# A change to a kernel

A Trainium2 kernel in Tile for eight cores. Each change is traced through the code before it is run; then its result is given, and at the end why.

## The inputs

From the reference program:

~~~python
kernel_name = 'mk_hybrid_d1_jaxref_r8_0e1078'
~~~

The reference program's inputs, by name, type and shape, before any split over the cores:

~~~text
L0_attn_a_x: bfloat16 [16, 256, 128]
L0_attn_a_Wqkv: bfloat16 [384, 128]
L0_attn_a_bqkv: bfloat16 [384]
L0_attn_a_Wproj: bfloat16 [128, 128]
L0_attn_a_bproj: bfloat16 [128]
L0_attn_a_qn_w: bfloat16 [8]
L0_attn_a_kn_w: bfloat16 [8]
L0_attn_b_Wq: bfloat16 [128, 128]
L0_attn_b_Wk: bfloat16 [128, 128]
L0_attn_b_Wv: bfloat16 [128, 128]
L0_attn_b_Wo: bfloat16 [128, 128]
L0_attn_b_lambda_q1: bfloat16 [8]
L0_attn_b_lambda_k1: bfloat16 [8]
L0_attn_b_lambda_q2: bfloat16 [8]
L0_attn_b_lambda_k2: bfloat16 [8]
L0_ffn_gate_w: bfloat16 [8, 128]
L0_ffn_w1: bfloat16 [8, 128, 128]
L0_ffn_w2: bfloat16 [8, 128, 128]
L0_ffn_w3: bfloat16 [8, 128, 128]
L0_ffn_w1s: bfloat16 [1, 128, 128]
L0_ffn_w2s: bfloat16 [1, 128, 128]
L0_ffn_w3s: bfloat16 [1, 128, 128]
~~~

## The kernel

This version passes the check below. Parts that the changes do not touch are left out, as marked.

~~~python
import contextlib
import heapq
import math
import numpy as np
import ml_dtypes
from concourse import mybir
import concourse.bass as bass
F32 = mybir.dt.float32
BF16 = mybir.dt.bfloat16
AF = mybir.ActivationFunctionType
OP = mybir.AluOpType
AX = mybir.AxisListType
LAMBDA_INIT = 0.8 - 0.6 * math.exp(-0.3 * 1)
P = 128
def input_shard_spec():
    return {"L0_attn_a_x": (("core_a", "core_b", "hbm"), None, None)}
def _rope_tables():
    T, d = 256, 8
    inv_freq = 1.0 / 10000.0 ** (np.arange(0, d, 2, dtype=np.float64) / d)
    pos = np.concatenate([np.arange(0, T, 2), np.arange(1, T, 2)]).astype(np.float64)
    freqs = np.repeat(pos[:, None] * inv_freq[None, :], 2, axis=-1)
    sv = (np.arange(0, d, 2, dtype=np.float64) + 0.4 * d) / (1.4 * d)
    power = (pos - T // 2) / 512.0
    scale = sv[None, :] ** power[:, None]
    scale = np.concatenate([scale, scale], axis=-1)
    sc = d ** -0.5
    cq, sq = np.cos(freqs) * scale * sc, np.sin(freqs) * scale * sc
    ck, sk = np.cos(freqs) / scale, np.sin(freqs) / scale
    tile = lambda a: np.tile(a.T, (16, 1))
    c = np.concatenate([tile(cq), tile(ck)], axis=1)
    s = np.concatenate([tile(sq), tile(sk)], axis=1)
    return np.concatenate([c, s], axis=1).astype(np.float32)
def bc_(ap, dim, n):
    sh = list(ap.shape)
    sh[dim] = n
    return ap.broadcast_to(sh)
def dv(n):
    return 0.067 + 0.00104 * n
def dv2(n):
    return 0.068 + 0.00052 * n
def ac(n, sbuf=False, aps=0):
    return (0.093 if sbuf else 0.051) + 0.000833 * n + 0.093 * aps
def pe(n):
    return 0.0006 * n
ALPHA = 1.0
N_WARM, WARM0 = 50, 0.4
SLOTS = {"h": 8, "S": 3, "pv": 1, "E": 16}
REC_LO, REC_HI = math.exp(-60.0), math.exp(60.0)
LAT = {"T": 0.195, "A": 0.17, "D": 0.15, "P": 0.15}
SAME = {"T": 0.0, "A": 0.143, "D": 0.127, "P": 0.106}
STAGE = [""]
PRIO = {"prep_a1": -20.0}
ORDER = """
0T 1T 2T 3T 4T 5T 6T 7T 8T 9T 10T 11T 12T 13T 14T 15T 16T 17T 78D 18T 50D 19T 20T 79D 21T 51D 22T 80A 23T 24T 52A 25T 85T 81A 53A 82D 58T 59T 100D 57T
63T 102D 60A 101D 83T 54D 26T 27T 103D 84D 28T 55T 104A 29T 86T 56D 105A 30T 64T 106D 87A 31T 32T 108D 33T 34T 35T 65A 107T 36T 37T 88D 38T 109T 39T
40T 41T 42T 70D 110A 43T 44T 45T 46T 66D 47T 89A 48T 49T 111T 92D 112T 90A 61D 67A 115T 91D 116T 125A 113A 62D 117A 94T 93T 114D 129A 97A 136P 118D
98A 68A 95D 119A 69D 247T 120A 96D 121A 242T 99D 122D 237T 126D 71T 72T 124T 123T 77D 137T 138T 73D 127T 128T 248A 139D 130D 140P 131D 243A 314P 250T
394D 134D 238A 252T 135D 133D 76D 251A 75D 171T 74D 132P 253A 235T 172A 240T 254T 236A 156T 241A 166T 149P 239T 157A 150P 245T 151P 244T 167A 152P
168T 246A 158T 169A 173T 249T 159A 163T 255D 170T 174A 161T 256D 160T 164A 257T 175T 258D 402T 162A 259T 407T 260D 403A 141T 144T 165T 261D 410T 408A
176D 400T 262D 177D 142T 411A 263P 143T 405T 145D 264P 178T 401A 412T 179D 148P 180T 406A 267P 395T 181D 404T 413A 182D 397T 409T 146P 183D 396A 268T
184D 147P 414T 269D 315T 185P 398A 276T 277T 270T 332T 278A 279D 327T 316A 271D 188D 399T 280D 272A 189T 317T 415D 333A 281P 190D 274D 273D 191T 198T
416D 197T 328A 325T 275D 200D 417T 283T 199A 192D 326A 418D 286T 201D 320T 284D 193A 419T 329T 287D 318A 289T 202D 290T 194D 321A 195D 420D 297T 196D
292A 296T 421D 299D 204T 291A 207T 319T 205D 298A 330T 293D 322T 153A 331A 211T 154P 300D 210T 294P 323A 334T 208D 212A 324T 301D 218T 213A 155P 422D
335D 217T 423P 214D 303T 220A 424P 336D 219A 215D 427P 337T 304D 338A 221D 339T 428T 340D 429A 222P 305D 341D 430T 436T 437T 306D 431D 438A 342D 439D
432A 343D 440D 344P 433D 224T 441D 434D 307P 435D 347D 308P 443T 225D 348T 226D 446T 311P 444D 349A 227D 350T 356T 447D 449T 228P 358A 351D 312T 229P
360D 357T 352A 456T 313D 451A 359D 354D 457T 353D 361P 458A 232D 450T 355D 453D 459A 363T 366T 452A 460D 233T 234A 364D 454P 476T 367D 474T 370T 477D
369T 372A 377T 376T 475D 483T 371A 461D 379A 478P 373D 463T 378A 479P 498D 485A 374D 484A 482P 501T 380D 499T 502A 576P 514T 480D 381D 500A 506T 481D
383T 464D 515A 465D 507A 516T 466D 384D 503T 467D 517A 511T 385D 468P 509T 386D 512A 387D 504T 471D 388P 518T 510A 587T 472T 505A 391D 579T 473D 513T
588A 392T 508T 393D 577T 580A 519D 486T 520D 488T 578A 584T 487D 521P 589T 585A 581T 489D 522P 582T 590A 495T 592T 523D 492P 583A 490D 594T 524D 491D
591T 593A 732D 525P 586T 496D 595A 740T 497D 738T 741A 494D 735T 493D 596T 739A 748T 654P 597D 526D 736A 743T 598D 527T 742T 749A 528D 745T 529T 744A
599P 750T 530D 746A 600P 531D 733T 532D 751A 601D 667T 533P 747T 602D 534P 734A 672T 752T 603P 668A 662T 537D 737T 673A 670T 753D 538T 663A 655T 754D
539D 671A 665T 755D 604D 547T 540T 546T 656A 756P 657T 549D 541D 605T 674T 548A 757D 666A 660T 606D 758D 550D 607T 658A 759P 669T 551D 608D 661A 609D
659T 542A 610D 664T 611D 543D 544D 675D 612P 545D 676D 553T 760D 615P 556T 677D 554A 761T 810D 678D 811D 555P 616T 679D 617A 762D 680D 557D 763T 618T
624T 625T 764D 626A 566T 619D 627D 681P 620A 765D 559T 628D 568A 766D 622D 567T 621D 767D 629D 561A 623D 560T 570D 569A 631T 768P 682D 562A 634T 563D
571P 632A 683T 771D 684A 635D 772T 685T 564D 633P 773A 644T 686D 645T 646A 774T 780T 781T 687D 573T 775D 688D 782A 812P 689D 783A 648D 638T 776A 690P
637T 647A 778D 777D 640A 693D 649P 779D 784D 694T 639A 787T 574D 790T 785D 788D 695A 575P 702T 791D 696T 703T 793T 704A 697D 705A 641D 794T 698A 801T
795A 800T 700D 706D 642P 699D 803A 707D 701D 797D 796A 712T 709T 802A 713D 651T 798P 710D 804D 722T 715T 724A 716T 652D 805P 723T 717A 726D 725A 719D
653P 718A 807T 727D 720D 808D 729T 809P 730D 731P
"""
class PT:
    def __init__(self, pool, tag, shape, dt, name, takes=None):
        self.pool, self.tag, self.shape, self.dt, self.name = pool, tag, shape, dt, name
        self.tile = None
        self.takes = takes or (tag,)
        self.users = []
    def __call__(self):
        if self.tile is None:
            self.tile = self.pool.tile(self.shape, self.dt, name=self.name, tag=self.tag)
        return self.tile[:]
class Graph:
    def __init__(self, slots):
        self.ops, self.writers, self.slots = [], {}, slots
    def __call__(self, engs, fn, r=(), w=(), t0=0.0, bias=0.0, unless=None, kills=()):
        if isinstance(engs, tuple):
            engs = [engs]
        i = len(self.ops)
        preds = set()
        for k in r:
            preds.update(self.writers[k])
        for k in w:
            self.writers.setdefault(k, [])
            if isinstance(k, PT):
                preds.update(x for x in self.writers[k] if self.ops[x]["engs"][0][0] != engs[0][0])
            self.writers[k].append(i)
        for k in set(r) | set(w):
            if isinstance(k, PT):
                k.users.append(i)
        self.ops.append(dict(engs=engs, fn=fn, preds=preds, t0=t0, bias=bias, stage=STAGE[0], unless=unless, kills=list(kills), spare=False, optin=False, pts=[k for k in dict.fromkeys(list(r) + list(w)) if isinstance(k, PT)]))
        return i
    def schedule(self):
        ops = self.ops
        n = len(ops)
        succ = [[] for _ in range(n)]
        for i, o in enumerate(ops):
            for p in o["preds"]:
                succ[p].append(i)
        bl = [0.0] * n
        for i in range(n - 1, -1, -1):
            e, d = ops[i]["engs"][0]
            bl[i] = d + max((bl[s] + (SAME[e] if ops[s]["engs"][0][0] == e else LAT[e]) for s in succ[i]), default=0.0)
        prio = [bl[i] + ops[i]["bias"] for i in range(n)]
        npred = [len(o["preds"]) for o in ops]
        rdy = {e: [o["t0"] for o in ops] for e in "TADP"}
        avail = [i for i in range(n) if npred[i] == 0]
        free = {e: 0.0 for e in "TADP"}
        slot = {k: [0.0] * v for k, v in self.slots.items()}
        held, left, lock = {}, {}, {}
        order = []
        t = 0.0
        events = []
        while len(order) < n:
            progress = True
            while progress:
                progress = False
                for e in "ATDP":
                    if free[e] > t + 1e-9:
                        continue
                    best = None
                    for i in avail:
                        o = ops[i]
                        d = next((x[1] for x in o["engs"] if x[0] == e), None)
                        if d is None or rdy[e][i] > t + 1e-9:
                            continue
                        if any(p in lock and lock[p][0] != e and lock[p][1] > t + 1e-9 for p in o["pts"]):
                            continue
                        if o["engs"][0][0] != e:
                            pe_, pd_ = o["engs"][0]
                            back = 0.0
                            for x in avail:
                                if x != i and prio[x] > prio[i] and ops[x]["engs"][0][0] == pe_ and rdy[pe_][x] <= t + d:
                                    back += ops[x]["engs"][0][1]
                            if max(free[pe_], t) + back * ALPHA + pd_ <= t + d:
                                continue
                        if best is not None and prio[i] <= prio[best[0]]:
                            continue
                        need = {}
                        for p in o["pts"]:
                            if p not in held:
                                for k in p.takes:
                                    need[k] = need.get(k, 0) + 1
                        if any(sum(x <= t + 1e-9 for x in slot[k]) < c for k, c in need.items()):
                            continue
                        best = (i, d)
                    if best is None:
                        continue
                    i, d = best
                    o = ops[i]
                    avail.remove(i)
                    for p in o["pts"]:
                        if p.tag != "E":
                            lock[p] = (e, max(t + d + LAT[e], lock[p][1] if p in lock else 0.0))
                            heapq.heappush(events, lock[p][1])
                        if p not in held:
                            held[p] = [next(j for j, x in enumerate(slot[k]) if x <= t + 1e-9) for k in p.takes]
                            for k, j in zip(p.takes, held[p]):
                                slot[k][j] = 1e18
                            left[p] = [len(set(p.users)), 0.0]
                        left[p][0] -= 1
                        left[p][1] = max(left[p][1], t + d + 0.12)
                        if left[p][0] == 0:
                            for k, j in zip(p.takes, held[p]):
                                slot[k][j] = left[p][1]
                            heapq.heappush(events, left[p][1])
                    free[e] = t + d
                    heapq.heappush(events, t + d)
                    order.append((t, i, e))
                    for s in succ[i]:
                        for e2 in "TADP":
                            rdy[e2][s] = max(rdy[e2][s], t + d + (SAME[e] if e2 == e else LAT[e]))
                        npred[s] -= 1
                        if npred[s] == 0:
                            avail.append(s)
                            for e2 in "TADP":
                                heapq.heappush(events, rdy[e2][s])
                    progress = True
            if len(order) == n:
                break
            for i in avail:
                if ops[i]["t0"] > t:
                    heapq.heappush(events, ops[i]["t0"])
            while events and events[0] <= t + 1e-9:
                heapq.heappop(events)
            assert events, "no schedule"
            t = heapq.heappop(events)
        self.makespan = max(tt + dict(ops[i]["engs"])[e] for tt, i, e in order)
        return order
def kernel(tc, ins, outs):
    nc = tc.nc
    out = outs[0]
    ident_d = nc.inline_tensor(np.eye(P).astype(ml_dtypes.bfloat16), name="ident_c")
    rope_d = nc.inline_tensor(_rope_tables(), name="rope_c")
    m4 = np.repeat((np.arange(P)[:, None] // 8 % 4 == np.arange(4)[None, :]).astype(np.float32), P, axis=1)
    mask_d = nc.inline_tensor(m4.astype(ml_dtypes.bfloat16), name="mask_c")
    V = {"D": nc.vector, "P": nc.gpsimd}
    with contextlib.ExitStack() as stack, tc.sbuf_pool(name="const", bufs=1) as cp, \
         tc.sbuf_pool(name="pexp", bufs=16) as pp, \
         tc.psum_pool(name="ph", bufs=SLOTS["h"]) as ph:
        every = [cp.tile([P, 8, 256], BF16, name=f"every{i}") for i in range(2)]
        every_m = [cp.tile([P, 8, 256], BF16, name=f"every_m{i}") for i in range(2)]
        mine_m = [cp.tile([P, 256], BF16, name=f"mine_m{i}") for i in range(2)]
        okall = cp.tile([P, 8, 1], F32, name="okall")
        mine = [cp.tile([P, 256], BF16, name=f"mine{i}") for i in range(2)]
        cc = stack.enter_context(tc.collective(replica_groups=[list(range(8))], shared_outs=[e[:] for e in every + every_m] + [okall[:]], sems=7))
        xb = cp.tile([P, 4, P], BF16, name="xb")
        ident = cp.tile([P, P], BF16, name="ident")
        mask = cp.tile([P, 4, P], BF16, name="mask")
        wqkv_r = cp.tile([P, 3, P], BF16, name="wqkv_r")
        wsq_r = cp.tile([P, 5, P], BF16, name="wsq_r")
        gate_r = cp.tile([8, P], BF16, name="gate_r")
        w1 = cp.tile([P, 9, P], BF16, name="w1")
        w3 = cp.tile([P, 9, P], BF16, name="w3")
        w2 = cp.tile([P, 9, P], BF16, name="w2")
        brow = cp.tile([P, 384], BF16, name="brow")
        bpb = cp.tile([P, P], BF16, name="bpb")
        nw = cp.tile([P, 2], BF16, name="nw")
        lam4 = cp.tile([P, 4, 8], BF16, name="lam4")
        rope = cp.tile([P, 2, 512], F32, name="rope")
        nc.scalar.preload_act_table_set("natural_log_exp_and_others")
        x = ins["L0_attn_a_x"]
        kM = {(k, b): cp.tile([P, 4, 256], BF16, name=f"kM{k}{b}") for k in "ab" for b in range(2)}
        for b in range(2):
            nc.gpsimd.memset(kM["a", b][:], 0.0)
        zeros = cp.tile([P, P], BF16, name="zeros")
        nc.vector.memset(zeros[:], 0.0)
        nc.vector.memset(brow[:], 0.0)
        nc.sync.dma_start(out=xb[:, 0:2], in_=x[0].rearrange("(p t) d -> p t d", t=2))
        nc.scalar.dma_start(out=wqkv_r[:], in_=ins["L0_attn_a_Wqkv"].rearrange("(g p) d -> p g d", p=P))
        nc.sync.dma_start(out=ident[:], in_=ident_d[:, :])
        nc.scalar.dma_start(out=brow[0:1, :], in_=ins["L0_attn_a_bqkv"][:].unsqueeze(0))
        nc.sync.dma_start(out=xb[:, 2:4], in_=x[1].rearrange("(p t) d -> p t d", t=2))
        nc.scalar.dma_start(out=nw[:, 0:1], in_=ins["L0_attn_a_qn_w"][:].partition_broadcast(16).unsqueeze(2))
        nc.sync.dma_start(out=nw[:, 1:2], in_=ins["L0_attn_a_kn_w"][:].partition_broadcast(16).unsqueeze(2))
        nc.sync.dma_start(out=mask[:], in_=mask_d.rearrange("p (h q) -> p h q", h=4))
        nc.sync.dma_start(out=wsq_r[:, 0], in_=ins["L0_attn_a_Wproj"][:, :])
# ... lines 255 to 267 left out
        ARR = dict(x0=2.25, ident=3.3, wqkv=2.6, brow=3.2, nw=4.5, mask=4.2, x1=3.7, wproj=6.0, gate=6.0, bpb=6.0, w1s=7.0, w1=8.0, w3=9.0, w2=11.0, wb=12.0, lam=9.0, rope=13.0)
        eps5 = cp.tile([P, 1], F32, name="eps5")
        eps6 = cp.tile([P, 1], F32, name="eps6")
        nc.vector.memset(eps5[:], 1e-5)
        nc.vector.memset(eps6[:], 1e-6)
        ones_r = cp.tile([P, P], BF16, name="ones_r")
        nc.vector.memset(ones_r[:], 1.0)
        le0 = cp.tile([P, 1], F32, name="le0")
        mhalf = cp.tile([P, 32], F32, name="mhalf")
        nc.vector.memset(mhalf[:], -0.5)
        va = [cp.tile([P, 2, 16, 9], BF16, name=f"va{b}") for b in range(2)]
        vb = [cp.tile([P, 2, 16, 17], BF16, name=f"vb{b}") for b in range(2)]
# ... lines 280 to 285 left out
        wqkvT = cp.tile([P, 384], BF16, name="wqkvT")
        wpT = cp.tile([P, 136], BF16, name="wpT")
        wbT = cp.tile([P, 4, P], BF16, name="wbT")
        wrT = cp.tile([P, 2, P], BF16, name="wrT")
        maskg = cp.tile([P, 4, P], BF16, name="maskg")
        gwq = cp.tile([P, 1], F32, name="gwq")
        lam = cp.tile([P, 1], F32, name="lam")
        xbp = cp.tile([P, 4, P], F32, name="xbp")
        x1 = [cp.tile([P, P], F32, name=f"x1_{u}") for u in range(4)]
        x2 = [cp.tile([P, P], F32, name=f"x2_{u}") for u in range(4)]
        x3 = [cp.tile([P, P], F32, name=f"x3_{u}") for u in range(4)]
        xTb = [cp.tile([P, 256], BF16, name=f"xTb{b}") for b in range(2)]
        g = Graph(SLOTS)
        BIAS = [0.0]
        seen = {}
        G = [g]
        recs = cp.tile([P, 4, 2, 16], F32, name="recs")
        ok1 = cp.tile([P, 128], BF16, name="ok1")
        ok2 = cp.tile([P, 128], BF16, name="ok2")
        onec = cp.tile([P, 1], BF16, name="onec")
        nc.vector.memset(onec[:], 1.0)
        okc = cp.tile([P, 1], F32, name="okc")
        good = cp.tile([1, 1], mybir.dt.int32, name="good")
        def op(engs, fn, r=(), w=(), t0=0.0, unless=None):
            return G[0](engs, fn, r, w, t0, BIAS[0], unless)
        def either(i, j, k):
            G[0].ops[i]["kills"] = [k]
            G[0].ops[k]["kills"] = [i, j]
            G[0].ops[k]["spare"] = True
        def stage(name):
            BIAS[0] = PRIO.get(name, 0.0)
            STAGE[0] = name
        def T(u, shape, dt, name):
            k = (u, name)
            if k not in seen:
                seen[k] = cp.tile(shape, dt, name=name, tag=f"{name}_{u}")
            return seen[k]
        def H(shape, dt, name):
            return PT(ph, "h", shape, dt, name)
        def evac(n, dst, src, r, w):
            return op([("D", dv2(n)), ("A", ac(n))], lambda e: nc.vector.tensor_copy(dst, src()) if e == "D" else nc.scalar.copy(dst, src()), r=r, w=w)
        def transpose_block(srcs, dst, r, w, t0=0.0):
            n = len(srcs)
            ps = H([P, 512], BF16, "ps_w")
            for i, s in enumerate(srcs):
                op(("T", 0.1), lambda e, i=i, s=s: nc.tensor.transpose(ps()[:, i * P:i * P + s.shape[0]], s, ident[0:s.shape[0], 0:s.shape[0]]), w=[ps], t0=t0)
            wd = (n - 1) * P + srcs[-1].shape[0]
            evac(wd, dst, lambda: ps()[:, 0:wd], [ps], w)
        def setup_a():
            transpose_block([wqkv_r[:, i] for i in range(3)], wqkvT[:], (), ["wqkvT"], ARR["ident"])
            op(("D", 0.07), lambda e: nc.vector.scalar_tensor_tensor(out=gwq[:], in0=nw[:, 0:1], scalar=8.0 ** -0.5, in1=nw[:, 1:2], op0=OP.mult, op1=OP.mult), w=["gwq"], t0=ARR["nw"] + 1.5)
            op(("D", 0.2), lambda e: V[e].tensor_scalar(out=maskg[:].rearrange("p a b -> p (a b)"), in0=mask[:].rearrange("p a b -> p (a b)"), scalar1=gwq[:, 0:1], scalar2=None, op0=OP.mult), r=["gwq"], w=["maskg"], t0=ARR["mask"])
        def setup_p():
            op(("P", 1.105), lambda e: nc.gpsimd.tensor_tensor(out=xbp[:], in0=xb[:], in1=bc_(bpb[:].unsqueeze(1), 1, 4), op=OP.add), w=["xbp"], t0=ARR["bpb"] + 2)
            transpose_block([wsq_r[:, 0], gate_r[:, :]], wpT[:], (), ["wpT0"], ARR["gate"] + 4)
            op(("P", 0.16), lambda e: nc.gpsimd.tensor_scalar(out=wpT[:, P:P + 8], in0=wpT[:, P:P + 8], scalar1=-1.0, scalar2=0.0, op0=OP.mult, op1=OP.add), r=["wpT0"], w=["wpT"])
        def setup_b():
            transpose_block([wsq_r[:, 1 + i] for i in range(4)], wbT[:].rearrange("p a b -> p (a b)"), (), ["wbT0"], ARR["wb"] + 6)
            op(("P", 0.257), lambda e: nc.gpsimd.tensor_scalar(out=wbT[:, 3], in0=wbT[:, 3], scalar1=1.0 - LAMBDA_INIT, scalar2=0.0, op0=OP.mult, op1=OP.add), r=["wbT0"], w=["woT"])
            src = wbT[:, 0:2].rearrange("p a (c t) -> p a c t", t=2)
            dst = wrT[:].rearrange("p a (c t) -> p a c t", t=2)
            op(("P", 0.265), lambda e: nc.gpsimd.tensor_scalar(out=dst[:, :, :, 0], in0=src[:, :, :, 1], scalar1=-1.0, scalar2=0.0, op0=OP.mult, op1=OP.add), r=["wbT0"], w=["wrT"])
            op(("P", 0.24), lambda e: nc.gpsimd.tensor_copy(dst[:, :, :, 1], src[:, :, :, 0]), r=["wbT0"], w=["wrT"])
            lp = cp.tile([P, 2, 8], F32, name="lp")
            l4 = lam4[:].rearrange("p (a c) d -> p a c d", c=2)
            ls = cp.tile([P, 2], F32, name="ls")
            l4b = cp.tile([P, 2, 4], F32, name="l4b")
            l2b = cp.tile([P, 2, 2], F32, name="l2b")
            le = cp.tile([P, 2], F32, name="le")
            op(("P", 0.17), lambda e: nc.gpsimd.tensor_tensor(out=lp[:], in0=l4[:, :, 0], in1=l4[:, :, 1], op=OP.mult), w=["lp"], t0=ARR["lam"] + 5)
            op(("P", 0.16), lambda e: nc.gpsimd.tensor_tensor(out=l4b[:], in0=lp[:, :, 0:4], in1=lp[:, :, 4:8], op=OP.add), r=["lp"], w=["l4b"])
            op(("P", 0.15), lambda e: nc.gpsimd.tensor_tensor(out=l2b[:], in0=l4b[:, :, 0:2], in1=l4b[:, :, 2:4], op=OP.add), r=["l4b"], w=["l2b"])
            op(("P", 0.15), lambda e: nc.gpsimd.tensor_tensor(out=ls[:], in0=l2b[:, :, 0], in1=l2b[:, :, 1], op=OP.add), r=["l2b"], w=["ls"])
            op(("A", 0.095), lambda e: nc.scalar.activation(le[:], ls[:], AF.Exp), r=["ls"], w=["le"])
            op(("P", 0.15), lambda e: nc.gpsimd.tensor_tensor(out=lam[:], in0=le[:, 1:2], in1=le[:, 0:1], op=OP.subtract), r=["le"], w=["lam0"])
            op(("P", 0.17), lambda e: nc.gpsimd.tensor_scalar(out=lam[:], in0=lam[:], scalar1=-LAMBDA_INIT, scalar2=None, op0=OP.add), r=["lam0"], w=["lam"])
        def ln_T(k, u, src, rk, dstT, wk):
# ... lines 363 to 368 left out
            K = lambda s: (s, k, u)
            op(("D", 0.202), lambda e: nc.vector.bn_stats(st[:], src), r=[rk], w=[K("st")])
            op(("D", 0.075), lambda e: nc.vector.bn_aggr(mv[:], st[:]), r=[K("st")], w=[K("mv")])
            op([("D", 0.069), ("P", 0.175)], lambda e: V[e].tensor_scalar(out=ve[:], in0=mv[:, 1:2], scalar1=1e-5, scalar2=None, op0=OP.add), r=[K("mv")], w=[K("ve")])
            op(("P", 0.505), lambda e: nc.gpsimd.tensor_tensor(out=rs[:], in0=ve[:], in1=mhalf[:, 0:1], op=OP.pow), r=[K("ve")], w=[K("rs")])
            i = op(("D", 0.07), lambda e: nc.vector.scalar_tensor_tensor(out=nb[:], in0=mv[:, 0:1], scalar=-1.0, in1=rs[:], op0=OP.mult, op1=OP.mult), r=[K("rs")], w=[K("nb")])
            j = op(("A", 0.386), lambda e: nc.scalar.activation(xn[:], src, AF.Identity, scale=rs[:, 0:1], bias=nb[:, 0:1]), r=[K("nb")], w=[K("xn")])
            k_ = op([("D", 0.256), ("P", 0.77)], lambda e: V[e].tensor_scalar(out=xn[:], in0=src, scalar1=mv[:, 0:1], scalar2=rs[:, 0:1], op0=OP.subtract, op1=OP.mult), r=[K("rs")], w=[K("xn")])
# ... lines 377 to 381 left out
            op(("T", 0.08), lambda e: nc.tensor.transpose(pt(), xn[:], ident[:]), r=[K("xn")], w=[pt])
            evac(P, dstT, pt, [pt], [wk])
        def proj(k, u, at, rk, w, rw, resid, rr, dst, wk):
            pt = H([P, P], BF16, "pt2")
            aT = T(u, [P, P], BF16, "aT")
            op(("T", 0.08), lambda e: nc.tensor.transpose(pt(), at, ident[:]), r=[rk], w=[pt])
            evac(P, aT[:], pt, [pt], [("aT", k, u)])
            pr = H([P, P], F32, "pr")
            op(("T", 0.08), lambda e: nc.tensor.matmul(pr(), lhsT=aT[:], rhs=w, start=True, stop=True), r=[("aT", k, u), rw], w=[pr])
            op(("D", dv(P)), lambda e: nc.vector.tensor_tensor(out=dst, in0=pr(), in1=resid, op=OP.add), r=[pr, rr], w=[wk])
        def mask_q(k, u, qT, rq):
            if qT is None:
                return qa[0][u]
            qM = T(u, [P, 4, P], BF16, "qM" if (k, u // 2) != ("b", 0) else "qMb")
            op([("D", 0.335), ("P", 1.15)], lambda e: V[e].tensor_tensor(out=qM[:], in0=bc_(qT.unsqueeze(1), 1, 4), in1=mask[:], op=OP.mult), r=[rq], w=[("qM", k, u)], t0=ARR["mask"])
            return qM
        def attend(k, u, b, qT, rq, v, rv, width):
# ... lines 399 to 401 left out
            for hq in range(4):
                Es = []
                for kt in range(2):
                    S = PT(ph, "h", [P, 4, P], F32, "S", ("h", "S"))
                    E = PT(pp, "E", [P, 4, P], BF16, "E")
                    op(("T", 0.3), lambda e, S=S, hq=hq, kt=kt: nc.tensor.matmul(S().rearrange("p a b -> p (a b)"), lhsT=kM[k, b][:, hq, kt * P:(kt + 1) * P], rhs=qM[:].rearrange("p a b -> p (a b)"), start=True, stop=True), r=[("qM", k, u), ("kM", k, b, hq, kt)], w=[S])
                    op(("A", 0.478), lambda e, S=S, E=E: nc.scalar.activation(E(), S(), AF.Exp), r=[S], w=[E])
                    Es.append(E)
                def pvs(e, Es=Es, hq=hq):
                    for i in range(4):
                        for kt in range(2):
                            nc.tensor.matmul(pvv()[:, 4 * hq + i], lhsT=Es[kt]()[:, i], rhs=v[:, kt, 4 * hq + i], start=kt == 0, stop=kt == 1)
                op(("T", 0.22), pvs, r=Es + [rv], w=[pv])
            return pv, pvv
        def attend_max(k, u, b, qT, rq, v, rv, width):
# ... lines 417 to 420 left out
            for hp in range(8):
                S = H([P, 2, 256], F32, "Sm")
                E = PT(pp, "E", [P, 4, P], BF16, "E")
                ET = PT(pp, "E", [P, 4, P], BF16, "E")
# ... lines 425 to 441 left out
        def prep_a0():
            qMs = []
            for t in range(2):
                u = t
                K = lambda *a: a + ("b0", u)
# ... lines 447 to 456 left out
                op(("D", 0.223), lambda e, xn=xn, mv=mv, rsl=rsl, u=u: nc.vector.tensor_scalar(out=xn[:], in0=xb[:, u], scalar1=mv[:, 0:1], scalar2=rsl[:, 0:1], op0=OP.subtract, op1=OP.mult), r=[K("rsl")], w=[K("xn")])
                op(("T", 0.107), lambda e, xn=xn, pt0=pt0: nc.tensor.transpose(pt0(), xn[:], ident[:]), r=[K("xn")], w=[pt0], t0=ARR["ident"])
# ... lines 459 to 461 left out
                op(("T", 0.25), lambda e, pq=pq: nc.tensor.matmul(pq(), lhsT=ones_r[:], rhs=brow[:], start=True, stop=False), w=[pq, K("bq")], t0=ARR["brow"])
                op(("T", 0.25), lambda e, pq=pq, xT=xT: nc.tensor.matmul(pq(), lhsT=xT[:], rhs=wqkvT[:], start=False, stop=True), r=[K("xT"), K("bq"), "wqkvT"], w=[pq])
                op(("A", 0.264), lambda e, pq=pq, sq=sq: nc.scalar.activation(sq[:], pq()[:, 0:256], AF.Square), r=[pq], w=[K("sq")])
                op(("D", 0.335), lambda e, ms=ms, sq=sq: nc.vector.tensor_reduce(out=ms[:], in_=sq[:].rearrange("p (h d) -> p h d", d=8), axis=AX.X, op=OP.add), r=[K("sq")], w=[K("ms")])
                op(("A", 0.21), lambda e, rs=rs, ms=ms: nc.scalar.activation(rs[:], ms[:], AF.Ln, scale=0.125, bias=eps6[:, 0:1]), r=[K("ms")], w=[K("rs0"), "ln"])
                op(("A", 0.12), lambda e, rs=rs: nc.scalar.activation(rs[:], rs[:], AF.Exp, scale=-0.5), r=[K("rs0")], w=[K("rs")])
                op(("D", 0.335), lambda e, qk=qk, pq=pq, rs=rs: nc.vector.tensor_tensor(out=qk[:].rearrange("p (h d) -> p h d", d=8), in0=pq()[:, 0:256].rearrange("p (h d) -> p h d", d=8),
                   in1=bc_(rs[:].unsqueeze(2), 2, 8), op=OP.mult), r=[K("rs"), pq], w=[K("qk")])
# ... lines 470 to 477 left out
        def prep_a(b):
# ... lines 479 to 489 left out
            K = lambda *s: s + (tg,)
# ... lines 491 to 521 left out
                   in1=bc_(rs[:, 32 * t:32 * t + 32].unsqueeze(2), 2, 8), op=OP.mult), r=[K("rs", t), pqs[t]], w=[K("qk", t)])
                for i in range(2):
                    op(("T", 0.107), lambda e, t=t, i=i: nc.tensor.transpose(pt()[:, i, t * P:(t + 1) * P], qk[:, t, i * P:(i + 1) * P], ident[:]), r=[K("qk", t)], w=[pt])
                op(("A", 0.158), lambda e, t=t: nc.scalar.copy(va[b][:, t, :, 0:8], pqs[t]()[:, 256:384].rearrange("p (h d) -> p h d", d=8)), r=[pqs[t]], w=[("va", b)])
            op([("D", 0.258), ("A", 0.357)], lambda e: nc.vector.tensor_scalar(out=qT[:], in0=pt()[:, 0], scalar1=gwq[:, 0:1], scalar2=None, op0=OP.mult) if e == "D" else nc.scalar.mul(qT[:], pt()[:, 0], gwq[:, 0:1]), r=[pt, "gwq"], w=[("qT", "a", b)])
            op([("A", 0.264), ("D", 0.2)], lambda e: nc.scalar.copy(kT[:], pt()[:, 1]) if e == "A" else nc.vector.tensor_copy(kT[:], pt()[:, 1]), r=[pt], w=[("kT", "a", b)])
            for i in range(4):
                sl = slice(32 * i, 32 * i + 32)
                op([("D", 0.134), ("P", 0.4)], lambda e, i=i, sl=sl: V[e].tensor_copy(kM["a", b][sl, i], kT[sl, :]), r=[("kT", "a", b)], w=[("kM", "a", b, i, 0), ("kM", "a", b, i, 1)])
            return qT
        def ffn(k, u, xin, rx, dst, wk):
            K = lambda *s: s + (k, u)
            xT = T(u, [P, P], BF16, "xTf")
            ln_T(k, u, xin, rx, xT[:], K("xTf"))
            gg = T(u, [P, 9, P], BF16, "g")
            th = T(u, [P, 9, P], BF16, "th")
            h3 = T(u, [P, 9, P], BF16, "h3")
            uu = T(u, [P, 9, P], BF16, "uu")
            mx = T(u, [P, 8], F32, "mx")
            ex = T(u, [P, 8], F32, "ex")
            sm = T(u, [P, 1], F32, "sm")
            mk = T(u, [P, 8], F32, "mk")
            rc = T(u, [P, 1], F32, "rc")
            sc = T(u, [P, 8], BF16, "sc")
            xe = T(u, [P, 8, P], BF16, "xe")
            bs = T(u, [P, 8, P], BF16, "bs")
            lg = H([P, 8], F32, "lg")
            op(("T", 0.03), lambda e: nc.tensor.matmul(lg(), lhsT=xT[:], rhs=wpT[:, P:P + 8], start=True, stop=True), r=[K("xTf"), "wpT"], w=[lg])
            op(("D", 0.073), lambda e: nc.vector.max(mx[:], lg()), r=[lg], w=[K("mx")])
            op(("A", 0.244), lambda e: nc.scalar.activation(ex[:], lg(), AF.Exp, scale=-1.0, bias=mx[:, 7:8], accum_out=sm[:]), r=[lg, K("mx")], w=[K("ex")])
            op(("D", 0.138), lambda e: nc.vector.scalar_tensor_tensor(out=mk[:], in0=lg(), scalar=mx[:, 6:7], in1=ex[:], op0=OP.is_le, op1=OP.mult), r=[lg, K("ex")], w=[K("mk")])
            op(("D", 0.075), lambda e: nc.vector.reciprocal(rc[:], sm[:]), r=[K("ex")], w=[K("rc")])
            op(("D", 0.133), lambda e: nc.vector.tensor_scalar(out=sc[:], in0=mk[:], scalar1=rc[:, 0:1], scalar2=None, op0=OP.mult), r=[K("mk"), K("rc")], w=[K("sc")])
            def experts(e0, n, xin_of, rxe):
                ha, hb = H([P, 512], F32, "ha"), H([P, 512], F32, "hb")
                av, bv = (lambda: ha()[:, 0:n * P].rearrange("p (n b) -> p n b", n=n)), (lambda: hb()[:, 0:n * P].rearrange("p (n b) -> p n b", n=n))
                sl = slice(e0, e0 + n)
                for w, v, ps in ((w1, av, ha), (w3, bv, hb)):
                    def mms(e, w=w, v=v):
                        h = v()
                        for i in range(n):
                            nc.tensor.matmul(h[:, i], lhsT=w[:, e0 + i], rhs=xin_of(e0 + i), start=True, stop=True)
                    op(("T", 0.07 * n), mms, r=[rxe], w=[ps])
                op(("A", ac(P * n)), lambda e: nc.scalar.activation(th[:, sl], av(), AF.Tanh, scale=0.5), r=[ha, "table"], w=[K("th", e0)])
                i = op([("A", ac(P * n)), ("D", dv(P * n))], lambda e: nc.scalar.copy(h3[:, sl], bv()) if e == "A" else nc.vector.tensor_copy(h3[:, sl], bv()), r=[hb], w=[K("h3", e0)])
                op(("D", dv(P * n)), lambda e: nc.vector.scalar_tensor_tensor(out=uu[:, sl], in0=th[:, sl], scalar=1.0, in1=av(), op0=OP.add, op1=OP.mult), r=[ha, K("th", e0)], w=[K("uu", e0)])
                j = op([("P", 0.141 + 0.242 * n), ("D", 0.068 + 0.067 * n)], lambda e: V[e].tensor_tensor(out=gg[:, sl], in0=uu[:, sl], in1=h3[:, sl], op=OP.mult), r=[K("uu", e0), K("h3", e0)], w=[K("g")])
                k = op(("D", dv(P * n)), lambda e: nc.vector.tensor_tensor(out=gg[:, sl], in0=uu[:, sl], in1=bv(), op=OP.mult), r=[hb, K("uu", e0)], w=[K("g")])
                either(i, j, k)
            experts(8, 1, lambda e: xT[:], K("xTf"))
            for ep in range(2):
                bc = H([P, 4, P], BF16, "bc")
                def bcm(e, ep=ep, bc=bc):
                    for i in range(4):
                        nc.tensor.transpose(bc()[:, i], bc_(sc[:, 4 * ep + i:4 * ep + i + 1], 1, P), ident[:])
                op(("T", 0.32), bcm, r=[K("sc")], w=[bc])
                half = slice(4 * ep, 4 * ep + 4)
                def xe1(e, half=half, bc=bc):
                    if e == "D":
                        nc.vector.tensor_tensor(out=xe[:, half], in0=bc(), in1=bc_(xT[:].unsqueeze(1), 1, 4), op=OP.mult)
                    else:
                        nc.scalar.copy(bs[:, half], bc())
                i1 = op([("D", 0.335), ("A", 0.478)], xe1, r=[bc], w=[K("bs", ep)])
                op(("P", 1.11), lambda e, half=half: V[e].tensor_tensor(out=xe[:, half], in0=bs[:, half], in1=bc_(xT[:].unsqueeze(1), 1, 4), op=OP.mult), r=[K("bs", ep)], w=[K("xe", ep)], unless=i1)
            for ep in range(2):
                experts(4 * ep, 4, lambda e: xe[:, e], K("xe", ep))
            y = H([P, P], F32, "y")
            def ym(e):
                for i, ee in enumerate([8, 0, 1, 2, 3, 4, 5, 6, 7]):
                    nc.tensor.matmul(y(), lhsT=gg[:, ee], rhs=w2[:, ee], start=i == 0, stop=i == 8)
            op(("T", 0.7), ym, r=[K("g")], w=[y])
            op(("D", dv(P)), lambda e: nc.vector.scalar_tensor_tensor(out=dst, in0=y(), scalar=0.5, in1=xin, op0=OP.mult, op1=OP.add), r=[y], w=[wk])
        def prep_b(b):
            xT = xTb[b]
            qT = T(f"b{b}", [P, 256], BF16, "qTb")
            ms = []
            for i, (wsrc, rw) in enumerate(((wbT, "wbT0"), (wrT, "wrT"))):
                pc = H([P, 512], F32, "pc")
                mi = T(f"b{b}{i}", [P, 512], BF16, "m1")
                ms.append(mi)
                def pcm(e, pc=pc, wsrc=wsrc):
                    for j in range(2):
                        nc.tensor.matmul(pc()[:, j * 256:(j + 1) * 256], lhsT=wsrc[:, j], rhs=xT[:], start=True, stop=True)
                op(("T", 0.35), pcm, r=[("xTb", 2 * b), ("xTb", 2 * b + 1), rw], w=[pc])
                op(("D", 0.602), lambda e, pc=pc, mi=mi, i=i: nc.vector.tensor_tensor(out=mi[:], in0=pc(), in1=rope[:, i], op=OP.mult), r=[pc], w=[("m1", b, i)])
            op([("D", 0.202), ("P", 0.63)], lambda e: V[e].tensor_tensor(out=qT[:], in0=ms[0][:, 0:256], in1=ms[1][:, 0:256], op=OP.add), r=[("m1", b, 0), ("m1", b, 1)], w=[("qT", "b", b)])
            for i in range(4):
                sl = slice(32 * i, 32 * i + 32)
                op([("D", 0.202), ("P", 0.63)], lambda e, i=i, sl=sl: V[e].tensor_tensor(out=kM["b", b][sl, i], in0=ms[0][sl, 256:512], in1=ms[1][sl, 256:512], op=OP.add), r=[("m1", b, 0), ("m1", b, 1)], w=[("kM", "b", b, i, 0), ("kM", "b", b, i, 1)])
            pvv = H([P, 2, P], F32, "pvv")
            vd = vb[b][:].rearrange("p t (h c) d -> p t h c d", c=2)
            pvr = lambda: pvv().rearrange("p t (h d) -> p t h d", d=16)
            def vm(e):
                for t in range(2):
                    nc.tensor.matmul(pvv()[:, t], lhsT=xT[:, t * P:(t + 1) * P], rhs=wbT[:, 2], start=True, stop=True)
            op(("T", 0.16), vm, r=[("xTb", 2 * b), ("xTb", 2 * b + 1), "wbT0"], w=[pvv])
            op([("A", 0.264), ("D", 0.335)], lambda e: (nc.scalar.copy if e == "A" else nc.vector.tensor_copy)(vd[:, :, :, 0, 0:16], pvr()), r=[pvv], w=[("vb", b)])
            op([("A", 0.357), ("D", 0.335)], lambda e: nc.scalar.mul(vd[:, :, :, 1, 0:16], pvr(), lam[:, 0:1]) if e == "A" else nc.vector.tensor_scalar(out=vd[:, :, :, 1, 0:16], in0=pvr(), scalar1=lam[:, 0:1], scalar2=None, op0=OP.mult), r=[pvv, "lam"], w=[("vb", b)])
            return qT
        def post_a(u, pv, pvv):
            rec = recs[:, u, 0]
            at = T(u, [P, P], BF16, "at")
            op(("D", 0.165), lambda e: nc.vector.reciprocal(rec, pvv()[:, :, 8]), r=[pv], w=[("rec", "a", u)])
            op(("D", 0.202), lambda e: nc.vector.tensor_tensor(out=at[:].rearrange("p (h d) -> p h d", d=8), in0=pvv()[:, :, 0:8], in1=bc_(rec.unsqueeze(2), 2, 8), op=OP.mult), r=[pv, ("rec", "a", u)], w=[("at", "a", u)])
            proj("a", u, at[:], ("at", "a", u), wpT[:, 0:P], "wpT0", xbp[:, u], "xbp", x1[u][:], ("x1", u))
        def post_b(u, pv, pvv):
            rec = recs[:, u, 1]
            at = T(u, [P, P], BF16, "at")
            m = T(u, [P, 16, 16], F32, "m")
            d = T(u, [P, 8, 16], F32, "d")
            sq = T(u, [P, 8, 16], F32, "sqb")
            ms = T(u, [P, 8], F32, "msb")
            rs = T(u, [P, 8], F32, "rsb")
            K = lambda s: (s, "b", u)
            mm = m[:].rearrange("p (h c) d -> p h c d", c=2)
            op(("D", 0.165), lambda e: nc.vector.reciprocal(rec, pvv()[:, :, 16]), r=[pv], w=[K("rec")])
            op(("D", 0.335), lambda e: nc.vector.tensor_tensor(out=m[:], in0=pvv()[:, :, 0:16], in1=bc_(rec.unsqueeze(2), 2, 16), op=OP.mult), r=[pv, K("rec")], w=[K("m")])
            op([("D", 0.202), ("P", 0.4)], lambda e: V[e].tensor_tensor(out=d[:], in0=mm[:, :, 0], in1=mm[:, :, 1], op=OP.add), r=[K("m")], w=[K("d")])
            op([("D", 0.202), ("P", 0.41), ("A", 0.2)], lambda e: nc.scalar.activation(sq[:], d[:], AF.Square) if e == "A" else V[e].tensor_tensor(out=sq[:], in0=d[:], in1=d[:], op=OP.mult), r=[K("d")], w=[K("sq")])
            op(("D", 0.202), lambda e: nc.vector.tensor_reduce(out=ms[:], in_=sq[:], axis=AX.X, op=OP.add), r=[K("sq")], w=[K("ms")])
            op(("D", 0.073), lambda e: nc.vector.tensor_scalar(out=ms[:], in0=ms[:], scalar1=1.0 / 16, scalar2=1e-5, op0=OP.mult, op1=OP.add), r=[K("ms")], w=[K("ms1")])
            op(("P", 1.619), lambda e: nc.gpsimd.tensor_tensor(out=rs[:], in0=ms[:], in1=mhalf[:, 0:8], op=OP.pow), r=[K("ms1")], w=[K("rs")])
            op([("D", 0.202), ("P", 0.4)], lambda e: V[e].tensor_tensor(out=at[:].rearrange("p (h d) -> p h d", d=16), in0=d[:], in1=bc_(rs[:].unsqueeze(2), 2, 16), op=OP.mult), r=[K("rs"), K("d")], w=[K("at")])
            proj("b", u, at[:], K("at"), wbT[:, 3], "woT", x2[u][:], ("x2", u), x3[u][:], ("x3", u))
        def run(att, qa, dst, send):
            for u in range(4):
                b, t = divmod(u, 2)
                qT = qa[b][:, t * P:(t + 1) * P] if b else None
                stage(f"att_a{u}")
                pv = att("a", u, b, qT, ("qT", "a", b), va[b], ("va", b), 9)
                stage(f"post_a{u}")
                post_a(u, *pv)
                stage(f"ffn_a{u}")
                ffn("a", u, x1[u][:], ("x1", u), x2[u][:], ("x2", u))
                stage(f"ln_b{u}")
                ln_T("lb", u, x2[u][:], ("x2", u), xTb[b][:, t * P:(t + 1) * P], ("xTb", u))
            qb = []
            for b in range(2):
                stage(f"prep_b{b}")
                qb.append(prep_b(b))
            for u in range(4):
                b, t = divmod(u, 2)
                stage(f"att_b{u}")
                pv = att("b", u, b, qb[b][:, t * P:(t + 1) * P], ("qT", "b", b), vb[b], ("vb", b), 17)
                stage(f"post_b{u}")
                post_b(u, *pv)
                stage(f"ffn_b{u}")
                ffn("b", u, x3[u][:], ("x3", u), dst[b][:, t * P:(t + 1) * P], ("mine", u))
                send(u)
        stage("warm")
        wt = PT(ph, "h", [P, 512], F32, "warm", ("h", "pv"))
        for i in range(N_WARM):
            g(("T", 0.11), lambda e: nc.tensor.matmul(wt()[:, 0:P], lhsT=zeros[:], rhs=zeros[:], start=True, stop=True), r=[("w", i - 1)] if i else [], w=[wt, ("w", i)], t0=WARM0, bias=-1000.0)
        qa = []
        for b in range(2):
            stage(f"prep_a{b}")
            qa.append(prep_a(b) if b else prep_a0())
        stage("setup_p")
        setup_p()
        stage("setup_b")
        setup_b()
        def bcast(dst, src, u, sem):
            b, t = divmod(u, 2)
            half = slice(t * P, (t + 1) * P)
            cc.remote_dma_broadcast_einops(dst[b][:, :, half], src[b][:, half], remote_sem=sem, repeat="R p f -> S p R f")
        def send(u):
            stage(f"send{u}")
            op(("P", 0.1), lambda e: bcast(every, mine, u, cc.sems[u]), r=[("mine", u)])
        run(attend, qa, mine, send)
        stage("flag")
        rv = recs[:].rearrange("p a b c -> p (a b c)")
        kr = [("rec", "a", u) for u in range(4)] + [("rec", "b", u) for u in range(4)]
        op(("D", 0.2), lambda e: nc.vector.tensor_scalar(out=ok1[:], in0=rv, scalar1=REC_LO, scalar2=None, op0=OP.is_ge), r=kr, w=["ok1"])
        op(("D", 0.2), lambda e: nc.vector.scalar_tensor_tensor(out=ok2[:], in0=rv, scalar=REC_HI, in1=ok1[:], op0=OP.is_le, op1=OP.mult, accum_out=okc[:]), r=["ok1"], w=["ok2"])
        op(("P", 0.1), lambda e: cc.remote_dma_broadcast_einops(okall[:], okc[:], remote_sem=cc.sems[4], repeat="R p f -> S p R f"), r=["ok2"])
        order = [(0, int(z[:-1]), z[-1]) for z in ORDER.split()]
        with tc.manual_schedule(engines={mybir.EngineType.PE, mybir.EngineType.Activation, mybir.EngineType.DVE, mybir.EngineType.Pool}):
            for t, i, e in order:
                g.ops[i]["fn"](e)
        o = out.rearrange("(r b) (p t) d -> b p r (t d)", b=2, t=2)
        cc.wait_inc(cc.sems[4], 16, acquire=[okall[:]])
        fl = ph.tile([1, 8], F32, name="fl", tag="h")
        okb = cp.tile([P, 8], BF16, name="okb")
        goodf = cp.tile([1, 1], F32, name="goodf")
        nc.vector.tensor_scalar(out=okb[:], in0=okall[:].rearrange("p r f -> p (r f)"), scalar1=128.0, scalar2=None, op0=OP.is_equal)
        nc.tensor.matmul(fl[:], lhsT=onec[:], rhs=okb[:], start=True, stop=True)
        nc.vector.tensor_reduce(out=goodf[:], in_=fl[:], axis=AX.X, op=OP.add)
        nc.vector.tensor_copy(good[:], goodf[:])
        for b in range(2):
            for t in range(2):
                cc.wait_inc(cc.sems[2 * b + t], 16, acquire=[every[b][:, :, t * P:(t + 1) * P]])
            store = nc.sync.dma_start(out=o[b], in_=every[b][:])
        with tc.issue_after(store.ins):
            n_good = nc.values_load(good[0:1, 0:1], min_val=0, max_val=P * 8)
        with tc.If(n_good < P * 8, preferred_fallthrough_block=False):
            safe = Graph({})
            for k in ("wqkvT", "gwq", "xbp", "wpT0", "wpT", "wbT0", "woT", "wrT", "lam") + (("qT", "a", 1), ("qM", "a", 0), ("qM", "a", 1), "maskg") + tuple(("kM", "a", b, i, t) for b in range(2) for i in range(4) for t in range(2)) + tuple(("va", b) for b in range(2)):
                safe.writers[k] = []
            safe.writers["table"] = []
            G[0] = safe
            run(attend_max, qa, mine_m, lambda u: None)
            for x in safe.ops:
                if x["unless"] is None and not x["spare"]:
                    x["fn"](x["engs"][0][0])
            for b in range(2):
                cc.remote_dma_broadcast_einops(every_m[b][:], mine_m[b][:], remote_sem=cc.sems[5 + b], repeat="R p f -> S p R f")
            for b in range(2):
                cc.wait_inc(cc.sems[5 + b], 16, acquire=[every_m[b][:]])
                nc.sync.dma_start(out=o[b], in_=every_m[b][:])
~~~

## The check

Each version is built for the chip and then run in the instruction-level simulator with its race detector on. The run must end, and the outputs must be finite and agree with the reference within bounds. A version can fail by a data race, a semaphore race, a deadlock, NaN or inf, wrong values, a read of memory that it has not written, or a refusal by the build. The simulator fills memory that was never written with NaN and refuses most reads of bytes that still belong to an earlier tile. Tile gives a tile its slot at its first write; tiles of one tag take their slots in the order in which the code first writes them, while other ready work may be reordered; a deadlock over slots is found when the kernel is built. The race detector takes semaphore waits and drains, with what follows from them, as order. Queue order serves between TensorE's matmuls and transposes, except in the row-tile case below; on another engine it does not order a compute instruction's write after an earlier compute instruction's read, whatever the distance. It also counts as data races, when nothing orders them, two engines on one PSUM bank and 32-partition quadrant, reads included; two matmuls from different row tiles of one tiling mode into one bank and quadrant; and two Pool instructions in which different Q7 cores both read or both write the same 16 partitions, the cores being counted from each operand's start partition. A wait on an engine's compute instruction covers its earlier compute instructions. Most reads of SBUF or PSUM bytes last written under another tensor's name are refused, padding included.

## Change 1, to the kernel above

~~~diff
--- before.py
+++ after.py
@@ -50,33 +50,6 @@
 SAME = {"T": 0.0, "A": 0.143, "D": 0.127, "P": 0.106}
 STAGE = [""]
 PRIO = {"prep_a1": -20.0}
-ORDER = """
-0T 1T 2T 3T 4T 5T 6T 7T 8T 9T 10T 11T 12T 13T 14T 15T 16T 17T 78D 18T 50D 19T 20T 79D 21T 51D 22T 80A 23T 24T 52A 25T 85T 81A 53A 82D 58T 59T 100D 57T
-63T 102D 60A 101D 83T 54D 26T 27T 103D 84D 28T 55T 104A 29T 86T 56D 105A 30T 64T 106D 87A 31T 32T 108D 33T 34T 35T 65A 107T 36T 37T 88D 38T 109T 39T
-40T 41T 42T 70D 110A 43T 44T 45T 46T 66D 47T 89A 48T 49T 111T 92D 112T 90A 61D 67A 115T 91D 116T 125A 113A 62D 117A 94T 93T 114D 129A 97A 136P 118D
-98A 68A 95D 119A 69D 247T 120A 96D 121A 242T 99D 122D 237T 126D 71T 72T 124T 123T 77D 137T 138T 73D 127T 128T 248A 139D 130D 140P 131D 243A 314P 250T
-394D 134D 238A 252T 135D 133D 76D 251A 75D 171T 74D 132P 253A 235T 172A 240T 254T 236A 156T 241A 166T 149P 239T 157A 150P 245T 151P 244T 167A 152P
-168T 246A 158T 169A 173T 249T 159A 163T 255D 170T 174A 161T 256D 160T 164A 257T 175T 258D 402T 162A 259T 407T 260D 403A 141T 144T 165T 261D 410T 408A
-176D 400T 262D 177D 142T 411A 263P 143T 405T 145D 264P 178T 401A 412T 179D 148P 180T 406A 267P 395T 181D 404T 413A 182D 397T 409T 146P 183D 396A 268T
-184D 147P 414T 269D 315T 185P 398A 276T 277T 270T 332T 278A 279D 327T 316A 271D 188D 399T 280D 272A 189T 317T 415D 333A 281P 190D 274D 273D 191T 198T
-416D 197T 328A 325T 275D 200D 417T 283T 199A 192D 326A 418D 286T 201D 320T 284D 193A 419T 329T 287D 318A 289T 202D 290T 194D 321A 195D 420D 297T 196D
-292A 296T 421D 299D 204T 291A 207T 319T 205D 298A 330T 293D 322T 153A 331A 211T 154P 300D 210T 294P 323A 334T 208D 212A 324T 301D 218T 213A 155P 422D
-335D 217T 423P 214D 303T 220A 424P 336D 219A 215D 427P 337T 304D 338A 221D 339T 428T 340D 429A 222P 305D 341D 430T 436T 437T 306D 431D 438A 342D 439D
-432A 343D 440D 344P 433D 224T 441D 434D 307P 435D 347D 308P 443T 225D 348T 226D 446T 311P 444D 349A 227D 350T 356T 447D 449T 228P 358A 351D 312T 229P
-360D 357T 352A 456T 313D 451A 359D 354D 457T 353D 361P 458A 232D 450T 355D 453D 459A 363T 366T 452A 460D 233T 234A 364D 454P 476T 367D 474T 370T 477D
-369T 372A 377T 376T 475D 483T 371A 461D 379A 478P 373D 463T 378A 479P 498D 485A 374D 484A 482P 501T 380D 499T 502A 576P 514T 480D 381D 500A 506T 481D
-383T 464D 515A 465D 507A 516T 466D 384D 503T 467D 517A 511T 385D 468P 509T 386D 512A 387D 504T 471D 388P 518T 510A 587T 472T 505A 391D 579T 473D 513T
-588A 392T 508T 393D 577T 580A 519D 486T 520D 488T 578A 584T 487D 521P 589T 585A 581T 489D 522P 582T 590A 495T 592T 523D 492P 583A 490D 594T 524D 491D
-591T 593A 732D 525P 586T 496D 595A 740T 497D 738T 741A 494D 735T 493D 596T 739A 748T 654P 597D 526D 736A 743T 598D 527T 742T 749A 528D 745T 529T 744A
-599P 750T 530D 746A 600P 531D 733T 532D 751A 601D 667T 533P 747T 602D 534P 734A 672T 752T 603P 668A 662T 537D 737T 673A 670T 753D 538T 663A 655T 754D
-539D 671A 665T 755D 604D 547T 540T 546T 656A 756P 657T 549D 541D 605T 674T 548A 757D 666A 660T 606D 758D 550D 607T 658A 759P 669T 551D 608D 661A 609D
-659T 542A 610D 664T 611D 543D 544D 675D 612P 545D 676D 553T 760D 615P 556T 677D 554A 761T 810D 678D 811D 555P 616T 679D 617A 762D 680D 557D 763T 618T
-624T 625T 764D 626A 566T 619D 627D 681P 620A 765D 559T 628D 568A 766D 622D 567T 621D 767D 629D 561A 623D 560T 570D 569A 631T 768P 682D 562A 634T 563D
-571P 632A 683T 771D 684A 635D 772T 685T 564D 633P 773A 644T 686D 645T 646A 774T 780T 781T 687D 573T 775D 688D 782A 812P 689D 783A 648D 638T 776A 690P
-637T 647A 778D 777D 640A 693D 649P 779D 784D 694T 639A 787T 574D 790T 785D 788D 695A 575P 702T 791D 696T 703T 793T 704A 697D 705A 641D 794T 698A 801T
-795A 800T 700D 706D 642P 699D 803A 707D 701D 797D 796A 712T 709T 802A 713D 651T 798P 710D 804D 722T 715T 724A 716T 652D 805P 723T 717A 726D 725A 719D
-653P 718A 807T 727D 720D 808D 729T 809P 730D 731P
-"""
 class PT:
     def __init__(self, pool, tag, shape, dt, name, takes=None):
         self.pool, self.tag, self.shape, self.dt, self.name = pool, tag, shape, dt, name
@@ -694,7 +667,8 @@
         op(("D", 0.2), lambda e: nc.vector.tensor_scalar(out=ok1[:], in0=rv, scalar1=REC_LO, scalar2=None, op0=OP.is_ge), r=kr, w=["ok1"])
         op(("D", 0.2), lambda e: nc.vector.scalar_tensor_tensor(out=ok2[:], in0=rv, scalar=REC_HI, in1=ok1[:], op0=OP.is_le, op1=OP.mult, accum_out=okc[:]), r=["ok1"], w=["ok2"])
         op(("P", 0.1), lambda e: cc.remote_dma_broadcast_einops(okall[:], okc[:], remote_sem=cc.sems[4], repeat="R p f -> S p R f"), r=["ok2"])
-        order = [(0, int(z[:-1]), z[-1]) for z in ORDER.split()]
+        order = g.schedule()
+        print("MAKESPAN", g.makespan)
         with tc.manual_schedule(engines={mybir.EngineType.PE, mybir.EngineType.Activation, mybir.EngineType.DVE, mybir.EngineType.Pool}):
             for t, i, e in order:
                 g.ops[i]["fn"](e)
~~~

### Trace

1. The diff, hunk by hunk.
 - Hunk 1 deletes the string `ORDER`, the fixed list of op number and engine pairs. No buffer is named there, but it decided which ops of `g` are emitted at all.
 - Hunk 2 replaces `order = [(0, int(z[:-1]), z[-1]) for z in ORDER.split()]` by `order = g.schedule()` and prints `g.makespan`. It touches every op of `g` that is emitted under `tc.manual_schedule`, so every "h", "E", "S" and "pv" slot and the const tiles that these ops use. No semaphore, shape or index is edited.

2. Is the tuple form the same? `schedule` does `order.append((t, i, e))`, and the loop reads `for t, i, e in order: g.ops[i]["fn"](e)`. The names agree. `self.makespan` is set before `return order`, and `dict(ops[i]["engs"])[e]` finds its key because `e` was matched in `o["engs"]`. The print is host code only, so the replacement runs as Python.

3. Does `schedule` keep dependences? `npred` starts at `len(o["preds"])`, and an op enters `avail` only at zero, so every emitted op follows its `preds`. Readers therefore come after all registered writers of their keys. Semaphores for these accesses are inserted from the tile accesses, so a different order among independent ops does not by itself remove a wait.

4. Does `schedule` emit the same set of ops? Its loop is `while len(order) < n`, with `n = len(ops)`, and ends with `if len(order) == n: break`. It therefore emits all ops. The fields `unless`, `kills`, `spare` and `optin` are stored in `__call__`, but no line of `schedule` reads them.

 Did the deleted list emit all of them? Around the first FFN it has `184D 185P 188D 189T 190D 191T 192D 193A 194D 195D 196D 197T 198T 199A 200D 201D 202D 204T 205D 207T 208D 210T 211T`. Numbers 186, 187, 203, 206 and 209 do not appear in the list. The old list chose among alternatives; the new one runs every alternative.

5. Mapping these numbers onto `ln_T` and `ffn` for u = 0, layer a.
 - In `ln_T`, rs is 185, `nb` 186, the `xn` activation 187 and the `xn` tensor_scalar 188. Transpose and evac are 189 and 190.
 - In `ffn`, `lg` is 191, max 192, Exp 193, mk 194, rc 195, sc 196. `experts(8, 1, ...)` gives 197, 198, 199, 200, 201, then j = 202 and k = 203.
 - The first trip of `for ep in range(2)` gives bcm 204, `xe1` 205 and the `unless=i1` op 206. The second gives 207, 208, 209.
 The counts agree with the gaps in the list.

6. Are the doubled `xn` ops harmful? 186 computes the bias and 187 applies scale and bias, and 188 computes the same normalisation by subtract and multiply. Both write `K("xn")`, and the transpose has `r=[K("xn")]`, so it waits for both. The second writer overwrites with nearly the same finite values. `either` sits in left-out lines there, but the two printed formulas are equivalent. This is redundant work only.

7. Are the doubled expert products harmful? j writes `gg[:, sl]` from `uu` and `h3`; k writes the same slice from `uu` and `bv()`. `h3` is written by i, which is also emitted, and j has `K("h3", e0)` in its reads. `ym` reads `K("g")`, whose writers include both. `hb` counts k among its users, so its model slot lasts until k. Equal products up to rounding, with every operand written.

8. Is the `unless` op harmless too? The pair is:
 `if e == "D": nc.vector.tensor_tensor(out=xe[:, half], in0=bc(), ...)`
 `else: nc.scalar.copy(bs[:, half], bc())`
 and then
 `op(("P", 1.11), ... V[e].tensor_tensor(out=xe[:, half], in0=bs[:, half], ...), r=[K("bs", ep)], w=[K("xe", ep)], unless=i1)`.
 On D, `xe1` writes `xe` and never touches `bs`. On A, it writes `bs`, and the Pool op finishes the product. The key `K("bs", ep)` is registered as written either way, so `schedule` sees the dependence as met even when no byte of `bs` was written. With 206 now always emitted, a D choice for 205 makes 206 read `bs[:, 0:4]` with no writer.

9. Who else could write `bs`? `bs = T(u, [P, 8, P], BF16, "bs")` is one tile per u, shared by layers a and b through `seen`. The only printed writer is `nc.scalar.copy(bs[:, half], bc())`. No memset of it is printed, and the fallback branch runs after this schedule. In layer a, the first use, a half is written only if that same `xe1` went to A.

10. Could every layer-a `xe1` go to A? The engines are `[("D", 0.335), ("A", 0.478)]`, so D is primary. For A the test is `if max(free[pe_], t) + back * ALPHA + pd_ <= t + d: continue`. A is refused whenever D's remaining busy time plus higher-priority ready backlog is at most 0.478 - 0.335 = 0.143. Avoiding the fault takes more than 0.143 of backlog, with A free, at all eight layer-a sites (u = 0..3, ep = 0, 1).
 The old list had D at each of them: 205D 208D, 284D 287D, 364D 367D, 444D 447D, with 285, 288, 365, 368 absent. The extra ops load A and Pool as well as D. Exact times cannot be formed because `prep_a`, `attend` and others are partly left out, but eight A choices in a row are very unlikely.

11. What follows at such a site? 206 takes 128 x 4 x 128 bf16 values from unwritten `bs` and overwrites `xe[:, half]`. `experts(4 * ep, 4, ...)` has `r=[K("xe", ep)]`, whose only registered writer is 206, so the expert matmuls would take the bad product. NaN in `x2` would be a consequence; the read of `bs` comes first.

12. Remaining places. Pool is a legal engine for 206: `bs`, `xT` and `xe` are SBUF, and the Trainium skill's PSUM page bars GpSimd only from PSUM. Slots: `schedule` takes "h" and "S" only when free in its model, with 8 "h" slots as in `bufs=SLOTS["h"]`. Could the greedy choice end in `assert events, "no schedule"`? S is capped at 3 and pv at 1, leaving 4 "h" slots, and `ha`/`hb` chains need no later "h" slot to finish. No cycle is seen in the printed lines, though left-out ones bar a full proof.

13. Weighing. Doubled alternatives are benign except where the first alternative writes a different buffer per engine. There the Pool op, now never skipped, reads `bs` that no instruction wrote. It is met before any NaN output and needs only one D choice among eight. The forecast is a failure by a read of memory never written; the nearest alternative label is NaN from the same read.

Verdict before the run: it reads memory that it has not written, or goes out of bounds (chance of passing: 4 in 100).

### Result

The version read memory that it had not written, or went out of bounds.

~~~text
concourse.bass_interp.WorkerFailure: Worker process crashed during simulation: 1 (exit code 1), 2 (exit code 1), 3 (exit code 1), 4 (exit code 1), 5 (exit code 1), 6 (exit code 1), 7 (exit code 1), 8 (exit code 1)
Worker 1 raised RuntimeError: Attempt to read data for sbuf tensor bs_266 (id: 124) accessed memory that's uninitialized
(The other workers' errors are in this exception's `raised`, and on stderr.)
~~~

## Trying a fix

Steps 8 and 11 found it: `bs_266` is the `bs` tile, read by the `unless=i1` op although `xe1` ran on D. The emission must skip that op after a primary-engine `xe1`. Step 7's redundant `spare` alternatives are also dropped, as the fallback loop does.

~~~diff
--- before.py
+++ after.py
@@ -671,5 +671,9 @@
         print("MAKESPAN", g.makespan)
         with tc.manual_schedule(engines={mybir.EngineType.PE, mybir.EngineType.Activation, mybir.EngineType.DVE, mybir.EngineType.Pool}):
+            ran = {i: e for t, i, e in order}
             for t, i, e in order:
+                u = g.ops[i]["unless"]
+                if g.ops[i]["spare"] or (u is not None and ran[u] == g.ops[u]["engs"][0][0]):
+                    continue
                 g.ops[i]["fn"](e)
         o = out.rearrange("(r b) (p t) d -> b p r (t d)", b=2, t=2)
~~~

The Pool op now runs only where `xe1` chose A and wrote `bs`; on D, `xe` is complete. In `experts`, each `spare` op leaves its i and j, the pair the fallback already uses. Order and engines stay those of the version that built, and skipping only shortens slot lifetimes. A left-out `unless` with another meaning, or a second fault in the new order hidden by the `bs` read, remains the risk; it looks small. Chance of passing: 85 in 100.

The patched version passed the check.

The run confirms that the patched version passes the simulator check; it was not run on a chip. The patch cures the fault: the Pool op is emitted only where `xe1` went to A. That skipping `spare` ops was needed is unproven, as no run tested it alone. It gives up the direct-product alternative k. `schedule` itself still ignores `unless` and `kills`, so its slots and the printed `MAKESPAN` count skipped ops; that is another place to mend.

## Why change 1 failed

The deciding rule is in the code: an op marked `unless=i1` belongs only to the case in which i1 ran on an engine other than its first, and a key registered as written does not mean that every buffer behind it was written. Before the change the list `ORDER` protected these lines, with 205D and 208D and without 206 and 209; in the fallback `if x["unless"] is None and not x["spare"]` does so. A chip run (not run) would be harmed too: a product made from unwritten SBUF contents would replace the correct `xe` product.

The trace in hindsight. The forecast was right, by the true cause. Steps 4 and 8 decided it, and both hold. Recounted: 205 and 206, then 208 and 209, for the first FFN; 0.478 - 0.335 = 0.143; 8 - 3 - 1 = 4 "h" slots. 284D, 287D, 364D, 367D, 444D and 447D stand in the deleted list.

Step 10's "very unlikely" was an estimate, and step 12's slot argument leans on left-out `attend` lines, as does step 6 on `either` in `ln_T`. The failing run settles that at least one "D" choice met unwritten `bs`, and that the version was built. The patched version keeps the scheduler's order and engine choices and passes. As it skips the `spare` ops, neither run tests the equality of the doubled products in steps 6 and 7.

To carry over. When a fixed order is replaced by a scheduler call, compare the set of emitted ops as well as their order: check that the choice between alternatives tied by `unless`, `kills` or `spare` is still made, and that no emitted op reads a buffer which the chosen engine's form of its producer did not write.
